# A change to a kernel

A Trainium2 kernel in raw Bass. Each change is traced through the code before it is run; then its result is given, and at the end why.

## The inputs

The reference program's inputs, by name, type and shape:

~~~text
x: float32 [8, 256, 128]
ctx_1024: float32 [8, 256, 128]
mask_BxS2_bf1: bool [8, 256]
L0_xattn_w_q: float32 [128, 128]
L0_xattn_w_k: float32 [128, 128]
L0_xattn_w_v: float32 [128, 128]
L0_xattn_w_o: float32 [128, 128]
L0_ffn_w_gate: int32 [384, 128]
L0_ffn_w_up: int32 [384, 128]
L0_ffn_w_down: int32 [128, 384]
~~~

## The kernel

This version passes the check below. Parts that the changes do not touch are left out, as marked.

~~~python
from contextlib import ExitStack
import concourse.bass as bass
from concourse import mybir
F32 = mybir.dt.float32
BF16 = mybir.dt.bfloat16
I32 = mybir.dt.int32
U8 = mybir.dt.uint8
ALU = mybir.AluOpType
ACT = mybir.ActivationFunctionType
AX = mybir.AxisListType
P = 128
HEADS = 16
DK = 8
PARTS = 3
PAIRS = ((0, 0), (0, 1), (0, 2), (1, 0), (1, 1), (2, 0))
MASK_ROW = DK * len(PAIRS)
MAX_ROWS = 96
SHIFT_ROW = 96
ROWS = SHIFT_ROW + 2
STAGES = 3
RING = 8
LANES = 4
VCOLS = 32
WEIGHT_SCALE = 1.0 / 127.0
EPS = 1e-5
ONES_PAIR = 1.0 + 0x3F80 / 2.0**23
class Step:
    def __init__(self, base, u, registers=None):
        self.base, self.u, self.registers = base, u, registers
    def count(self, c, unit=1):
        n = self.u + c + 1
        return (self.base + n) * unit if self.registers is None else self.registers[n, unit]
    def stage(self, c):
        return ((self.base if self.registers is None else 1) + self.u + c) % STAGES
PLACES = {}
def run_jobs(eng, jobs):
    for name, pos, cond, fn in sorted(jobs, key=lambda j: PLACES.get((eng, j[0]), j[1])):
        if cond:
            fn()
def build(nc, x, ctxT, mask, wqT, wkT, wvT, woT, wguT, wdT, out):
    B, S, D = x.shape
    TT = S // P
    HALF = HEADS // 2
    CH = wdT.shape[1]
    SCALE = float(DK) ** -0.5
    with ExitStack() as ctx:
        def sb(name, shape, dt):
            return ctx.enter_context(nc.sbuf_tensor(name, shape, dt))
        def bank(name):
            return ctx.enter_context(nc.psum_tensor(name, [P, 512], F32))
        def sem(name):
            return ctx.enter_context(nc.semaphore(name))
# ... lines 53 to 57 left out
        post_bank = pv_bank[1]
        chunk_bank = (pv_bank[0], bank_a, bank_b)
# ... lines 60 to 65 left out
        wgu_int = sb("wgu_int", [P, CH, 2, P], I32)
        wd_int = sb("wd_int", [P, CH, D], I32)
        wgu = sb("wgu", [P, CH, 2, P], F32)
        wd = sb("wd", [P, CH, D], F32)
# ... lines 70 to 73 left out
        x_in = sb("x_in", [P, STAGES, TT, D], F32)
# ... lines 75 to 92 left out
        max_t = [sb(f"max_t{g}", [2 * HALF, S], BF16) for g in range(2)]
        probs = sb("probs", [P, RING, TT, S], F32)
        pv_t = sb("pv_t", [P, 2, S], F32)
        recip = sb("recip", [P, 2 * TT, LANES, 2], F32)
        attn = sb("attn", [P, 2 * TT, 2, LANES, DK], F32)
        attn_t = sb("attn_t", [P, S], F32)
        x1 = sb("x1", [P, TT, D], F32)
        tanh = sb("tanh", [P, CH, S], F32)
        gated = sb("gated", [P, CH, S], F32)
        hidden = sb("hidden", [P, CH, S], F32)
        y = sb("y", [P, TT, D], F32)
        wk_in, wq_in, wv_in, wo_in, wgu_in, wd_in = (sem(f"{w}_in") for w in ("wk", "wq", "wv", "wo", "wgu", "wd"))
        mask_in, mask_row_in = sem("mask_in"), sem("mask_row_in")
        x_loaded, ctx_loaded, res_loaded = sem("x_loaded"), sem("ctx_loaded"), sem("res_loaded")
        k_spread, q_spread = sem("k_spread"), sem("q_spread")
        shift_spread = [sem(f"shift_spread{g}") for g in range(2)]
        stored = sem("stored")
        K_SPREAD, Q_SPREAD = 16 * (len(PAIRS) + 1), 16 * len(PAIRS)
        ident_zero, ident_ready = sem("ident_zero"), sem("ident_ready")
        ops_filled = [sem(f"ops_filled{i}") for i in range(STAGES)]
        k_filled, table_loaded = sem("k_filled"), sem("table_loaded")
        v_zero, v_filled, consts_ready = sem("v_zero"), sem("v_filled"), sem("consts_ready")
        mask_sub, mask_ready = sem("mask_sub"), sem("mask_ready")
        weights_ready = sem("weights_ready")
# ... lines 117 to 128 left out
        xn_t_ready = [sem("xn1_t_ready"), sem("xn2_t_ready")]
        pv_copied = [sem(f"pv_copied{g}") for g in range(2)]
# ... lines 131 to 142 left out
        y_done = sem("y_done")
# ... lines 144 to 147 left out
        block = ctx.enter_context(nc.Block())
        def wait(eng, s, n):
            if not isinstance(n, int) or n > 0:
                eng.wait_ge(s, n)
        def settle(eng):
            eng.wait_ge(consts_ready, 1)
        def steps(eng, step, *units):
            step(Step(0, 0), False, True, True, True)
            with eng.Fori(0, (B - 2) // STAGES) as i:
                registers = {(n, unit): eng.snap((i * STAGES + 1 + n) * unit)
                             for unit in units for n in range(STAGES + 3)}
                for value in registers.values():
                    eng.to_reg(value)
                for u in range(STAGES):
                    step(Step(i * STAGES + 1, u, registers), True, True, True, True)
            step(Step(B - 1, 0), True, True, False, False)
            step(Step(B, 0), True, False, False, False)
        @block.sync
        def _(sp):
            def load(at, c):
                b = at.base + at.u + c
                b = b if isinstance(b, int) else b & (B - 1)
                settle(sp)
                wait(sp, x_loaded, at.count(c - 1, 16))
                wait(sp, xn_done[0], at.count(c - STAGES))
                sp.dma_start(x_in[:, at.stage(c)], x[b].rearrange("(t p) d -> p t d", p=P)).then_inc(x_loaded, 16)
                settle(sp)
                wait(sp, ctx_loaded, at.count(c - 1, 16))
                wait(sp, v_proj, at.count(c - STAGES))
                sp.dma_start(ctx_t[:, at.stage(c)], ctxT[b]).then_inc(ctx_loaded, 16)
            def spread_k(at, c):
                b = at.base + at.u + c
                b = b if isinstance(b, int) else b & (B - 1)
                ops = k_ops[at.stage(c)]
                settle(sp)
                wait(sp, k_spread, at.count(c - 1, K_SPREAD))
                wait(sp, scores_ready[HEADS - 1], at.count(c - STAGES))
                wait(sp, k_part3, at.count(c))
                for n, (_, part) in enumerate(PAIRS):
                    sp.dma_start(ops[DK * n:DK * (n + 1)], k_parts[:, at.stage(c), part]).then_inc(k_spread, 16)
                sp.dma_start(ops[MASK_ROW:MASK_ROW + 1],
                             mask_row[0:1, bass.ds(b * S, S)].rearrange("o (n s) -> o n s", n=1)
                             .broadcast_to([1, HEADS, S])).then_inc(k_spread, 16)
            def spread_q(at, c):
                ops = q_ops[at.stage(c)]
                wait(sp, q_spread, at.count(c - 1, Q_SPREAD))
                wait(sp, q_part3, at.count(c))
                for n, (part, _) in enumerate(PAIRS):
                    sp.dma_start(ops[DK * n:DK * (n + 1)], q_parts[:, at.stage(c), part]).then_inc(q_spread, 16)
            def spread_shift(at, c, g):
                wait(sp, max_t_ready[g], at.count(c))
                sp.dma_start(q_ops[at.stage(c)][SHIFT_ROW:ROWS, HALF * g:HALF * (g + 1)],
                             max_t[g][:, :]).then_inc(shift_spread[g], 16)
            def spread_early(c, side, parts):
                for part in parts:
                    sp.wait_ge(((q_part1, q_part2, q_part3), (k_part1, k_part2, k_part3))[side][part], c + 1)
                    for n, pair in enumerate(PAIRS):
                        if pair[side] == part:
                            sp.dma_start((q_ops, k_ops)[side][c][DK * n:DK * (n + 1)],
                                         (q_parts, k_parts)[side][:, c, part])\
                                .then_inc((q_spread, k_spread)[side], 16)
            def spread_mask(c):
                sp.dma_start(k_ops[c][MASK_ROW:MASK_ROW + 1],
                             mask_row[0:1, c * S:(c + 1) * S].rearrange("o (n s) -> o n s", n=1)
                             .broadcast_to([1, HEADS, S])).then_inc(k_spread, 16)
            start = Step(0, 0)
            sp.dma_start(ctx_t[:, 0], ctxT[0]).then_inc(ctx_loaded, 16)
            sp.dma_start(x_in[:, 0], x[0].rearrange("(t p) d -> p t d", p=P)).then_inc(x_loaded, 16)
            sp.dma_start(wv[:, :], wvT).then_inc(wv_in, 16)
            sp.dma_start(mask_u8[:, :], mask).then_inc(mask_in, 16)
# ... lines 218 to 226 left out
            sp.wait_ge(ops_filled[1], 2)
            sp.wait_ge(k_spread, K_SPREAD)
            spread_early(1, 1, (0, 1, 2))
            spread_mask(1)
            sp.wait_ge(q_spread, Q_SPREAD)
            spread_early(1, 0, (0, 1, 2))
            spread_shift(start, 0, 0)
            sp.dma_start(wo[:, :], woT).then_inc(wo_in, 16)
            sp.dma_start(wgu_int[:, :, :, :], wguT).then_inc(wgu_in, 16)
            sp.dma_start(wd_int[:, :, :], wdT).then_inc(wd_in, 16)
            load(start, 2)
            sp.wait_ge(ops_filled[2], 2)
            def load_res(at):
                b = at.base + at.u
                settle(sp)
                wait(sp, res_loaded, at.count(-1, 16))
                sp.dma_start(x_res[:, at.stage(0)], x[b].rearrange("(t p) d -> p t d", p=P))\
                    .then_inc(res_loaded, 16)
            def store(at):
                b = at.base + at.u - 1
                settle(sp)
                wait(sp, y_done, at.count(-1))
                sp.dma_start(out[b].rearrange("(t p) d -> p t d", p=P), y[:, :, :]).then_inc(stored, 16)
                settle(sp)
                wait(sp, stored, at.count(-1, 16))
            def step(at, before, now, ahead, next2):
                jobs = [("shift1", 0, now, lambda: spread_shift(at, 0, 1)),
                    ("load", 1, next2, lambda: load(at, 3)),
                    ("spread_k", 2, next2, lambda: spread_k(at, 2)),
                    ("res", 3, now, lambda: load_res(at)),
                    ("spread_q", 4, next2, lambda: spread_q(at, 2)),
                    ("shift0", 5, ahead, lambda: spread_shift(at, 1, 0)),
                    ("store", 6, before, lambda: store(at))]
                run_jobs("sp", jobs)
            steps(sp, step, 1, 16, K_SPREAD, Q_SPREAD)
            sp.wait_ge(k_spread, (B + 1) * K_SPREAD)
            sp.wait_ge(q_spread, (B + 1) * Q_SPREAD)
            sp.wait_ge(x_loaded, (B + 2) * 16)
            sp.wait_ge(ctx_loaded, (B + 2) * 16)
        @block.tensor
        def _(pe):
            def project_k(at, c):
                wait(pe, ctx_loaded, at.count(c, 16))
                if c != 1:
                    wait(pe, v_ready, at.count(c - 1))
                pe.matmul(proj_bank[c][:, 0:S], wk[:, :], ctx_t[:, at.stage(c)], start=True, stop=True).then_inc(k_proj, 1)
            def turn_xn(at, c):
                wait(pe, xn_done[0], at.count(c))
                wait(pe, k_rest_done, at.count(c))
                for t in range(TT):
                    mm = pe.transpose(proj_bank[c][:, t * P:(t + 1) * P], xn[:, 0, t], ident[:, :])
                mm.then_inc(xn_turned[0], 1)
            def project_q(at, c):
                wait(pe, xn_t_ready[0], at.count(c))
                pe.matmul(proj_bank[c][:, 0:S], wq[:, :], xn_t[:, 0], start=True, stop=True).then_inc(q_proj, 1)
            def project_v(at, c):
                wait(pe, q_rest_done, at.count(c))
                for t in range(TT):
                    mm = pe.matmul(proj_bank[c][:, t * P:(t + 1) * P], ctx_t[:, at.stage(c), t * P:(t + 1) * P], wv[:, :],
                                   start=True, stop=True)
                mm.then_inc(v_proj, 1)
            def max_scores(at, c, k):
                if k == 0:
                    wait(pe, k_spread, at.count(c, K_SPREAD))
                    wait(pe, q_spread, at.count(c, Q_SPREAD))
                if k >= 2:
                    wait(pe, max_done[k - 2], at.count(c))
                else:
                    wait(pe, max_done[k + HEADS - 2], at.count(c - 1))
                for t in range(TT):
                    mm = pe.matmul(max_bank[k % 2][:, t * S:(t + 1) * S],
                                   q_ops[at.stage(c)][0:MAX_ROWS, k, t * P:(t + 1) * P],
                                   k_ops[at.stage(c)][0:MAX_ROWS, k, :], start=True, stop=True)
                mm.then_inc(max_scores_ready[k], 1)
            def turn_max(at, c, g):
                wait(pe, max_part2[g], at.count(c))
                if g == 1:
                    wait(pe, max_t_ready[0], at.count(c))
                turned = bank_a[:, :].bitcast(BF16)
                for t in range(TT):
                    mm = pe.transpose(turned[0:2 * HALF, t * P:(t + 1) * P],
                                      max_parts[:, g, t].rearrange("p i h -> p (i h)"), ident_bf[:, :])
                mm.then_inc(max_turned[g], 1)
            def scores(at, k):
                if k % HALF == 0:
                    wait(pe, shift_spread[k // HALF], at.count(0, 16))
                if k >= 2:
                    wait(pe, probs_ready[k - 2], at.count(0))
# ... lines 315 to 321 left out
            def times_v(at, c, quad):
                wait(pe, probs_ready[LANES * quad + LANES - 1], at.count(c))
                g, first = quad // 2, quad % 2 == 0
                if quad == 0:
                    wait(pe, v_ready, at.count(c))
                if first:
                    wait(pe, pv_copied[g], at.count(c - 1))
                for t in range(TT):
                    for lane in range(LANES):
                        k = LANES * quad + lane
                        mm = pe.matmul(pv_bank[g][VCOLS * lane:VCOLS * (lane + 1), 0:S],
                                       v_ops[at.stage(c)][:, t, k, :], probs[:, k % RING, t],
                                       start=first and t == 0, stop=not first and t == TT - 1)
                mm.then_inc(pv_done[quad], 1)
            def turn_pv(at):
                wait(pe, pv_copied[1], at.count(-1))
                for t in range(TT):
                    for g in range(2):
# ... lines 340 to 354 left out
            def turn_xn2(at):
                wait(pe, xn_done[1], at.count(-1))
                for t in range(TT):
                    mm = pe.transpose(post_bank[:, t * P:(t + 1) * P], xn[:, 1, t], ident[:, :])
                mm.then_inc(xn_turned[1], 1)
            def project_gate_up(at, n):
                wait(pe, xn_t_ready[1], at.count(-1))
                to = chunk_bank[n]
                for i in range(2):
                    mm = pe.matmul(to[:, i * S:(i + 1) * S], wgu[:, n, i], xn_t[:, 1], start=True, stop=True)
                mm.then_inc(gate_up[n], 1)
            def project_down(at, t):
                for n in range(CH):
                    if t == 0:
                        wait(pe, hidden_done[n], at.count(-1))
                    mm = pe.matmul(chunk_bank[0][:, t * P:(t + 1) * P], hidden[:, n, t * P:(t + 1) * P], wd[:, n],
                                   start=n == 0, stop=n == CH - 1)
                if t == TT - 1:
                    mm.then_inc(down_proj, 1)
            start = Step(0, 0)
            pe.wait_ge(wk_in, 16)
            project_k(start, 0)
            project_k(start, 1)
            pe.wait_ge(ident_ready, 2)
            turn_xn(start, 0)
            pe.wait_ge(wq_in, 16)
            project_q(start, 0)
            pe.wait_ge(wv_in, 16)
            project_v(start, 0)
            turn_xn(start, 1)
            project_q(start, 1)
            project_v(start, 1)
            for k in range(HEADS):
                max_scores(start, 0, k)
                if k == HALF + 1:
                    pe.wait_ge(v_ready, 2)
                    turn_max(start, 0, 0)
            pe.wait_ge(k_filled, STAGES)
            pe.wait_ge(wo_in, 16)
            pe.wait_ge(weights_ready, 2)
            def step(at, before, now, ahead, next2):
                def first_bank_a():
                    if before: wait(pe, hidden_done[1], at.count(-2)) if False else None
                def c_bank():
                    if now: wait(pe, pv_copied[0], at.count(0))
                    project_gate_up(at, 0)
                def c_bank1():
                    if ahead: wait(pe, max_t_ready[0], at.count(1))
                    project_gate_up(at, 1)
                def c_bank2():
                    if next2: wait(pe, v_ready, at.count(2))
                    project_gate_up(at, 2)
                jobs = [("scores%d" % k, k, now, lambda k=k: scores(at, k)) for k in range(HEADS)]
                jobs += [("max%d" % k, k + .02, ahead, lambda k=k: max_scores(at, 1, k)) for k in range(HEADS)]
                jobs += [("turn_max1", .1, now, lambda: turn_max(at, 0, 1)),
                    ("pv3", 1.1, before, lambda: times_v(at, -1, 3)),
                    ("project_k", 2.1, next2, lambda: project_k(at, 2)),
                    ("turn_pv", 3.1, before, lambda: turn_pv(at)),
                    ("turn_xn", 3.2, next2, lambda: turn_xn(at, 2)),
                    ("turn_attn", 5.1, before, lambda: turn_attn(at)),
                    ("pv0", 5.2, now, lambda: times_v(at, 0, 0)),
                    ("project_q", 5.3, next2, lambda: project_q(at, 2)),
                    ("project_attn", 6.1, before, lambda: project_attn(at)),
                    ("project_v", 7.1, next2, lambda: project_v(at, 2)),
                    ("pv1", 9.1, now, lambda: times_v(at, 0, 1)),
                    ("turn_max0", 9.2, ahead, lambda: (wait(pe, max_t_ready[1], at.count(0)), turn_max(at, 1, 0))),
                    ("turn_xn2", 10.1, before, lambda: turn_xn2(at)),
                    ("gu0", 11.1, before, c_bank), ("gu1", 12.1, before, c_bank1), ("gu2", 13.1, before, c_bank2),
                    ("pv2", 13.2, now, lambda: times_v(at, 0, 2)),
                    ("down0", 15.1, before, lambda: project_down(at, 0)),
                    ("down1", 15.2, before, lambda: project_down(at, 1))]
                run_jobs("pe", jobs)
            steps(pe, step, 1, 16, K_SPREAD, Q_SPREAD)
        @block.scalar
        def _(act):
            def part1_k(at, c):
                wait(act, k_proj, at.count(c))
                wait(act, k_spread, at.count(c - STAGES, K_SPREAD))
                act.activation(k_parts[:, at.stage(c), 0], proj_bank[c][:, 0:S], ACT.Copy).then_inc(k_part1, 1)
            def part2_k(at, c):
                wait(act, k_rest_done, at.count(c))
                act.activation(k_parts[:, at.stage(c), 1], k_rest[:, :], ACT.Copy).then_inc(k_part2, 1)
            def copy_xn_t(at, c, norm):
                wait(act, xn_turned[norm], at.count(c))
                act.activation(xn_t[:, norm], (post_bank if norm else proj_bank[c])[:, 0:S], ACT.Copy).then_inc(xn_t_ready[norm], 1)
            def part1_q(at, c):
                wait(act, q_proj, at.count(c))
                wait(act, q_spread, at.count(c - STAGES, Q_SPREAD))
                act.activation(q_parts[:, at.stage(c), 0], proj_bank[c][:, 0:S], ACT.Copy).then_inc(q_part1, 1)
            def part2_q(at, c):
                wait(act, q_rest_done, at.count(c))
                act.activation(q_parts[:, at.stage(c), 1], q_rest[:, :], ACT.Copy).then_inc(q_part2, 1)
            def place_v(at, c):
                wait(act, v_proj, at.count(c))
                wait(act, pv_done[3], at.count(c - STAGES))
                to = v_ops[at.stage(c)][:, :, :, :].rearrange("p t (g s l) c -> p (t g) s l c", g=2, s=2)
                of = proj_bank[c][:, 0:TT * D].rearrange("p (n s l d) -> p n s l d", s=2, l=LANES, d=DK)
# ... lines 452 to 454 left out
            def copy_max_t(at, c, g):
                wait(act, max_turned[g], at.count(c))
                act.activation(max_t[g][:, :], bank_a[:, :].bitcast(BF16)[0:2 * HALF, 0:S], ACT.Copy)\
                    .then_inc(max_t_ready[g], 1)
            def exp(at, k):
                if k % LANES == 0:
                    quad = k // LANES
                    if quad >= 2:
                        wait(act, pv_done[quad - 2], at.count(0))
                    else:
                        wait(act, pv_done[quad + 2], at.count(-1))
                wait(act, scores_ready[k], at.count(0))
                act.activation(probs[:, k % RING].rearrange("p t s -> p (t s)"), score_bank[k % 2][:, :], ACT.Exp,
                               scale=SCALE).then_inc(probs_ready[k], 1)
            def copy_pv(at, c, g):
                wait(act, pv_done[2 * g + 1], at.count(c))
                act.activation(pv_t[:, g], pv_bank[g][:, 0:S], ACT.Copy).then_inc(pv_copied[g], 1)
            def copy_attn_t(at):
                wait(act, attn_turned, at.count(-1))
                act.activation(attn_t[:, :], post_bank[:, 0:S], ACT.Copy).then_inc(attn_t_ready, 1)
            def gate_tanh(at, n):
                wait(act, gate_up[n], at.count(-1))
                act.activation(tanh[:, n], chunk_bank[n][:, 0:S], ACT.Tanh, scale=0.5 * WEIGHT_SCALE)\
                    .then_inc(tanh_ready[n], 1)
            def fill_shift(i):
                act.activation(k_ops[i][SHIFT_ROW:ROWS].rearrange("p h s -> p (h s)").bitcast(F32),
                               ident[SHIFT_ROW:ROWS, 0:1].broadcast_to([2, HEADS * S // 2]), ACT.Copy,
                               bias=ONES_PAIR, scale=0.0).then_inc(k_filled, 1)
            act.dma_start(wk[:, :], wkT).then_inc(wk_in, 16)
            act.dma_start(wq[:, :], wqT).then_inc(wq_in, 16)
            start = Step(0, 0)
            act.wait_ge(ident_ready, 1)
            act.activation(tanh[:, 0, 0:1], ident[:, 0:1], ACT.Exp).then_inc(table_loaded, 1)
            part1_k(start, 0)
            part2_k(start, 0)
            part1_k(start, 1)
            copy_xn_t(start, 0, 0)
            part1_q(start, 0)
            part2_q(start, 0)
            part2_k(start, 1)
            act.wait_ge(v_filled, 2)
            place_v(start, 0)
            copy_xn_t(start, 1, 0)
            part1_q(start, 1)
            part2_q(start, 1)
            act.wait_ge(v_filled, 4)
            place_v(start, 1)
            fill_shift(0)
            fill_shift(1)
            copy_max_t(start, 0, 0)
            fill_shift(2)
            act.wait_ge(v_filled, 2 * STAGES)
            act.wait_ge(wgu_in, 16)
            act.activation(wgu[:, :, :, :], wgu_int[:, :, :, :], ACT.Copy).then_inc(weights_ready, 1)
            act.wait_ge(wd_in, 16)
            act.activation(wd[:, :, :], wd_int[:, :, :], ACT.Copy).then_inc(weights_ready, 1)
            def step(at, before, now, ahead, next2):
                jobs = [("exp%d" % k, k, now, lambda k=k: exp(at, k)) for k in range(HEADS)]
                jobs += [("copy_max1", 1.1, now, lambda: copy_max_t(at, 0, 1)),
                    ("copy_pv1", 2.1, before, lambda: copy_pv(at, -1, 1)),
                    ("part1_k", 2.2, next2, lambda: part1_k(at, 2)),
                    ("part2_k", 3.1, next2, lambda: part2_k(at, 2)),
                    ("copy_xn", 4.1, next2, lambda: copy_xn_t(at, 2, 0)),
                    ("part1_q", 5.1, next2, lambda: part1_q(at, 2)),
                    ("copy_attn", 6.1, before, lambda: copy_attn_t(at)),
                    ("part2_q", 6.2, next2, lambda: part2_q(at, 2)),
                    ("place_v", 8.1, next2, lambda: place_v(at, 2)),
                    ("copy_max0", 10.1, ahead, lambda: copy_max_t(at, 1, 0)),
                    ("copy_pv0", 10.2, now, lambda: copy_pv(at, 0, 0)),
                    ("copy_xn2", 11.1, before, lambda: copy_xn_t(at, -1, 1)),
                    ("tanh0", 12.1, before, lambda: gate_tanh(at, 0)),
                    ("tanh1", 13.1, before, lambda: gate_tanh(at, 1)),
                    ("tanh2", 14.1, before, lambda: gate_tanh(at, 2))]
                run_jobs("act", jobs)
            steps(act, step, 1, K_SPREAD, Q_SPREAD)
        @block.vector
        def _(dve):
            def norm_stats(at, c, norm):
                if norm == 0:
                    wait(dve, x_loaded, at.count(c, 16))
                else:
                    wait(dve, x1_done, at.count(c))
                for t in range(TT):
                    of = x_in[:, at.stage(c), t] if norm == 0 else x1[:, t]
                    ins = dve.bn_stats(stats[:, norm, t], of)
                ins.then_inc(stats_done[norm], 1)
            def norm_moments(at, c, norm):
                settle(dve)
                wait(dve, stats_done[norm], at.count(c))
                if norm == 0:
                    wait(dve, xn_done[0], at.count(c - 1))
                for t in range(TT):
                    ins = dve.bn_aggr(moments[:, norm, t], stats[:, norm, t])
                ins.then_inc(moments_done[norm], 1)
            def add_eps(at, c, norm):
                settle(dve)
                wait(dve, moments_done[norm], at.count(c))
                dve.tensor_scalar(var_eps[:, norm], moments[:, norm, :, 1], EPS, None, ALU.add)\
                    .then_inc(var_done[norm], 1)
            def normalise_rows(at, c, norm):
                settle(dve)
                wait(dve, rstd_done[norm], at.count(c))
                if norm == 0:
                    wait(dve, xn_turned[0], at.count(c - 1))
                for t in range(TT):
                    of = x_in[:, at.stage(c), t] if norm == 0 else x1[:, t]
                    ins = dve.tensor_scalar(xn[:, norm, t], of, moments[:, norm, t, 0:1], rstd[:, norm, t:t + 1],
                                            ALU.subtract, ALU.mult)
                ins.then_inc(xn_done[norm], 1)
            def rest_k(at, c):
                wait(dve, k_part1, at.count(c))
                dve.tensor_tensor(k_rest[:, :], proj_bank[c][:, 0:S], k_parts[:, at.stage(c), 0], ALU.subtract).then_inc(k_rest_done, 1)
            def rest_q(at, c):
                wait(dve, q_part1, at.count(c))
                dve.tensor_tensor(q_rest[:, :], proj_bank[c][:, 0:S], q_parts[:, at.stage(c), 0], ALU.subtract).then_inc(q_rest_done, 1)
            def head_max(at, c, k):
                wait(dve, max_scores_ready[k], at.count(c))
                dve.tensor_reduce(neg_max[:, k // HALF, :, k % HALF],
                                  max_bank[k % 2][:, :].rearrange("p (t s) -> p t s", t=TT), AX.X, ALU.max,
                                  negate=True).then_inc(max_done[k], 1)
            def part1_max(at, c, g):
                wait(dve, max_done[HALF * g + HALF - 1], at.count(c))
                dve.tensor_copy(max_parts[:, g, :, 0], neg_max[:, g]).then_inc(max_part1[g], 1)
            def part2_max(at, c, g):
                wait(dve, max_part1[g], at.count(c))
                dve.tensor_tensor(max_parts[:, g, :, 1], neg_max[:, g], max_parts[:, g, :, 0], ALU.subtract)\
                    .then_inc(max_part2[g], 1)
# ... lines 582 to 585 left out
            def normalise(at):
                wait(dve, recip_done, at.count(-1))
                for s in range(2):
                    ins = dve.tensor_tensor(attn[:, :, s], turned[:, :, :, DK * s:DK * (s + 1)],
                                            recip[:, :, :, s:s + 1].broadcast_to([P, 2 * TT, LANES, DK]), ALU.mult)
                ins.then_inc(attn_done, 1)
            def residual(at):
                wait(dve, attn_proj, at.count(-1))
                wait(dve, res_loaded, at.count(-1, 16))
                dve.tensor_tensor(x1[:, :, :], post_bank[:, 0:TT * D].rearrange("p (t d) -> p t d", t=TT),
                                  x_res[:, at.stage(-1)], ALU.add).then_inc(x1_done, 1)
            def gate(at, n):
                both = chunk_bank[n]
                wait(dve, tanh_ready[n], at.count(-1))
                dve.scalar_tensor_tensor(out=gated[:, n], in0=tanh[:, n], scalar=1.0, in1=both[:, 0:S],
                                         op0=ALU.add, op1=ALU.mult).then_inc(gated_done[n], 1)
            def times_up(at, n):
                both = chunk_bank[n]
                wait(dve, gated_done[n], at.count(-1))
                dve.tensor_tensor(hidden[:, n], both[:, S:2 * S], gated[:, n], ALU.mult)\
                    .then_inc(hidden_done[n], 1)
            def output(at, last):
                if last:
                    wait(dve, stored, at.count(-2, 16))
                wait(dve, down_proj, at.count(-1))
                dve.scalar_tensor_tensor(out=y[:, :, :], in0=chunk_bank[0][:, 0:TT * D].rearrange("p (t d) -> p t d", t=TT),
                                         scalar=0.5 * WEIGHT_SCALE**3, in1=x1[:, :, :],
                                         op0=ALU.mult, op1=ALU.add).then_inc(y_done, 1)
            def fill_k(i):
                dve.memset(k_ops[i][0:MAX_ROWS].rearrange("p h s -> p (h s)").bitcast(F32), 0.0)\
                    .then_inc(ops_filled[i], 1)
            def last_part(rest, parts, ready, done, n):
                dve.wait_ge(ready, n + 1)
                dve.tensor_tensor(parts[:, n, 2], rest[:, :], parts[:, n, 1], ALU.subtract).then_inc(done, 1)
# ... lines 620 to 637 left out
            last_part(k_rest, k_parts, k_part2, k_part3, 1)
            normalise_rows(start, 1, 0)
            rest_q(start, 1)
            last_part(q_rest, q_parts, q_part2, q_part3, 1)
            for k in range(HEADS):
                head_max(start, 0, k)
                if k == HALF:
                    part1_max(start, 0, 0)
                if k == HALF + 1:
                    part2_max(start, 0, 0)
            def step(at, before, now, ahead, next2):
                jobs = [("max%d" % k, k, ahead, lambda k=k: head_max(at, 1, k)) for k in range(HEADS)]
                jobs += [("part1_max1", .1, now, lambda: part1_max(at, 0, 1)),
                    ("stats", .2, next2, lambda: norm_stats(at, 2, 0)),
                    ("part2_max1", .3, now, lambda: part2_max(at, 0, 1)),
                    ("moments", .4, next2, lambda: norm_moments(at, 2, 0)),
                    ("eps", 1.1, next2, lambda: add_eps(at, 2, 0)),
                    ("rest_k", 2.1, next2, lambda: rest_k(at, 2)),
                    ("recip", 4.1, before, lambda: reciprocals(at)),
                    ("norm", 5.1, before, lambda: normalise(at)),
                    ("rest_q", 6.1, next2, lambda: rest_q(at, 2)),
                    ("residual", 7.1, before, lambda: residual(at)),
                    ("stats2", 7.2, before, lambda: norm_stats(at, -1, 1)),
                    ("moments2", 7.3, before, lambda: norm_moments(at, -1, 1)),
                    ("eps2", 7.4, before, lambda: add_eps(at, -1, 1)),
                    ("norm2", 8.05, before, lambda: normalise_rows(at, -1, 1)),
                    ("part1_max0", 8.1, ahead, lambda: part1_max(at, 1, 0)),
                    ("part2_max0", 9.1, ahead, lambda: part2_max(at, 1, 0)),
                    ("gate0", 12.1, before, lambda: gate(at, 0)),
                    ("up0", 13.1, before, lambda: times_up(at, 0)),
                    ("gate1", 13.2, before, lambda: gate(at, 1)),
                    ("up1", 14.1, before, lambda: times_up(at, 1)),
                    ("gate2", 14.2, before, lambda: gate(at, 2)),
                    ("up2", 15.1, before, lambda: times_up(at, 2)),
                    ("output", 15.2, before, lambda: output(at, not now))]
                run_jobs("dve", jobs)
            steps(dve, step, 1, 16)
        @block.gpsimd
        def _(pool):
            def inverse_root(at, c, norm):
                wait(pool, var_done[norm], at.count(c))
                pool.tensor_tensor(rstd[:, norm], var_eps[:, norm], minus_half[:, :], ALU.pow)\
                    .then_inc(rstd_done[norm], 1)
            def normalise(at, c):
                settle(pool)
                wait(pool, rstd_done[0], at.count(c))
                wait(pool, xn_turned[0], at.count(c - 1))
                for t in range(TT):
                    ins = pool.tensor_scalar(xn[:, 0, t], x_in[:, at.stage(c), t], moments[:, 0, t, 0:1],
                                             rstd[:, 0, t:t + 1], ALU.subtract, ALU.mult)
                ins.then_inc(xn_done[0], 1)
            def last_part_k(at, c):
                wait(pool, k_part2, at.count(c))
                pool.tensor_tensor(k_parts[:, at.stage(c), 2], k_rest[:, :], k_parts[:, at.stage(c), 1], ALU.subtract).then_inc(k_part3, 1)
            def last_part_q(at, c):
                wait(pool, q_part2, at.count(c))
                pool.tensor_tensor(q_parts[:, at.stage(c), 2], q_rest[:, :], q_parts[:, at.stage(c), 1], ALU.subtract).then_inc(q_part3, 1)
            def fill_q(i):
                pool.memset(q_ops[i][0:MAX_ROWS].rearrange("p h s -> p (h s)").bitcast(F32), ONES_PAIR)\
                    .then_inc(ops_filled[i], 1)
            pool.memset(minus_half[:, :], -0.5).then_inc(consts_ready, 1)
            pool.memset(ident[:, :], 0.0).then_inc(ident_zero, 1)
            pool.memset(ident_bf[:, :], 0.0).then_inc(ident_zero, 1)
            pool.wait_ge(ident_zero, 2)
            for m in (ident, ident_bf):
                pool.affine_select(out=m[:, :], in_=m[:, :], compare_op=ALU.not_equal, fill=1.0, base=0,
                                   pattern=[[-1, P]], channel_multiplier=1).then_inc(ident_ready, 1)
            def fill_k(i):
                pool.memset(k_ops[i][0:MAX_ROWS].rearrange("p h s -> p (h s)").bitcast(F32), 0.0)\
                    .then_inc(ops_filled[i], 1)
            def fill_v(i):
                pool.memset(v_ops[i][:, :, :, :], 0.0).then_inc(v_zero, 1)
                pool.wait_ge(v_zero, i + 1)
                for s in range(2):
                    to = v_ops[i][:, :, :, :].rearrange("p t (g s l) c -> p (t g) s l c", g=2, s=2)
                    pool.memset(to[:, :, s, :, 2 * DK + s:2 * DK + s + 1], 1.0).then_inc(v_filled, 1)
            start = Step(0, 0)
            fill_q(0)
            pool.wait_ge(consts_ready, 1)
            inverse_root(start, 0, 0)
            fill_v(0)
            inverse_root(start, 1, 0)
            fill_k(1)
            fill_q(1)
            fill_v(1)
            fill_k(2)
            fill_q(2)
            fill_v(2)
            def step(at, before, now, ahead, next2):
                jobs = [("root", 0, next2, lambda: inverse_root(at, 2, 0)),
                    ("normalise", 1, next2, lambda: normalise(at, 2)),
                    ("last_k", 3, next2, lambda: last_part_k(at, 2)),
                    ("last_q", 6, next2, lambda: last_part_q(at, 2)),
                    ("root2", 8, before, lambda: inverse_root(at, -1, 1))]
                run_jobs("pool", jobs)
            steps(pool, step, 1)
INPUTS = ("x", "ctxT", "mask", "wqT", "wkT", "wvT", "woT", "wguT", "wdT")
def kernel(x, ctx_1024, mask_BxS2_bf1, L0_xattn_w_q, L0_xattn_w_k, L0_xattn_w_v, L0_xattn_w_o, L0_ffn_w_gate,
           L0_ffn_w_up, L0_ffn_w_down):
    import concourse.bacc as bacc
    import numpy as np
    from concourse.bass_utils import run_bass_kernel_spmd
    def by_place(w):
        w = np.asarray(w)
        return w.reshape(HEADS, DK, w.shape[1]).transpose(2, 1, 0).reshape(w.shape[1], HEADS * DK)
    ctx = np.asarray(ctx_1024)
    gate, up, down = (np.asarray(w) for w in (L0_ffn_w_gate, L0_ffn_w_up, L0_ffn_w_down))
# ... lines 745 to 758 left out
    aps = [nc.dram_tensor(name, arrays[name].shape, mybir.dt.from_np(arrays[name].dtype), kind="ExternalInput").ap()
           for name in INPUTS]
    out = nc.dram_tensor("out", arrays["x"].shape, F32, kind="ExternalOutput").ap()
# ... lines 762 to 765 left out
~~~

## The check

Each version is built for the chip and then run in the instruction-level simulator with its race detector on. The run must end, and the outputs must be finite and agree with the reference within bounds. A version can fail by a data race, a semaphore race, a deadlock, NaN or inf, wrong values, a read of memory that it has not written, or a refusal by the build. The simulator fills memory that was never written with NaN and refuses most reads of bytes that still belong to an earlier tile.

## Change 1, to the kernel above

~~~diff
--- before.py
+++ after.py
@@ -33,8 +33,8 @@
     def stage(self, c):
         return ((self.base if self.registers is None else 1) + self.u + c) % STAGES
 PLACES = {}
-def run_jobs(eng, jobs):
-    for name, pos, cond, fn in sorted(jobs, key=lambda j: PLACES.get((eng, j[0]), j[1])):
+def run_jobs(eng, jobs, phase):
+    for name, pos, cond, fn in sorted(jobs, key=lambda j: PLACES.get((eng, j[0], phase), PLACES.get((eng, j[0]), j[1]))):
         if cond:
             fn()
 def build(nc, x, ctxT, mask, wqT, wkT, wvT, woT, wguT, wdT, out):
@@ -96,11 +96,11 @@
         recip = sb("recip", [P, 2 * TT, LANES, 2], F32)
         attn = sb("attn", [P, 2 * TT, 2, LANES, DK], F32)
         attn_t = sb("attn_t", [P, S], F32)
-        x1 = sb("x1", [P, TT, D], F32)
+        x1 = sb("x1", [P, STAGES, TT, D], F32)
         tanh = sb("tanh", [P, CH, S], F32)
         gated = sb("gated", [P, CH, S], F32)
         hidden = sb("hidden", [P, CH, S], F32)
-        y = sb("y", [P, TT, D], F32)
+        y = sb("y", [P, STAGES, TT, D], F32)
         wk_in, wq_in, wv_in, wo_in, wgu_in, wd_in = (sem(f"{w}_in") for w in ("wk", "wq", "wv", "wo", "wgu", "wd"))
         mask_in, mask_row_in = sem("mask_in"), sem("mask_row_in")
         x_loaded, ctx_loaded, res_loaded = sem("x_loaded"), sem("ctx_loaded"), sem("res_loaded")
@@ -230,11 +230,11 @@
             spread_mask(1)
             sp.wait_ge(q_spread, Q_SPREAD)
             spread_early(1, 0, (0, 1, 2))
+            load(start, 2)
             spread_shift(start, 0, 0)
             sp.dma_start(wo[:, :], woT).then_inc(wo_in, 16)
             sp.dma_start(wgu_int[:, :, :, :], wguT).then_inc(wgu_in, 16)
             sp.dma_start(wd_int[:, :, :], wdT).then_inc(wd_in, 16)
-            load(start, 2)
             sp.wait_ge(ops_filled[2], 2)
             def load_res(at):
                 b = at.base + at.u
@@ -246,18 +246,20 @@
                 b = at.base + at.u - 1
                 settle(sp)
                 wait(sp, y_done, at.count(-1))
-                sp.dma_start(out[b].rearrange("(t p) d -> p t d", p=P), y[:, :, :]).then_inc(stored, 16)
+                sp.dma_start(out[b].rearrange("(t p) d -> p t d", p=P), y[:, at.stage(-1)]).then_inc(stored, 16)
                 settle(sp)
                 wait(sp, stored, at.count(-1, 16))
             def step(at, before, now, ahead, next2):
+                ffn, last, prev = before and (ahead or not now), not now, Step(B - 1, 0)
                 jobs = [("shift1", 0, now, lambda: spread_shift(at, 0, 1)),
                     ("load", 1, next2, lambda: load(at, 3)),
                     ("spread_k", 2, next2, lambda: spread_k(at, 2)),
                     ("res", 3, now, lambda: load_res(at)),
                     ("spread_q", 4, next2, lambda: spread_q(at, 2)),
                     ("shift0", 5, ahead, lambda: spread_shift(at, 1, 0)),
-                    ("store", 6, before, lambda: store(at))]
-                run_jobs("sp", jobs)
+                    ("store", 6, ffn, lambda: store(at))]
+                jobs += [("x_store", 5.5, last, lambda: store(prev))]
+                run_jobs("sp", jobs, "8" if not now else "7" if not ahead else "l")
             steps(sp, step, 1, 16, K_SPREAD, Q_SPREAD)
             sp.wait_ge(k_spread, (B + 1) * K_SPREAD)
             sp.wait_ge(q_spread, (B + 1) * Q_SPREAD)
@@ -326,6 +328,8 @@
                     wait(pe, v_ready, at.count(c))
                 if first:
                     wait(pe, pv_copied[g], at.count(c - 1))
+                if quad == 2:
+                    wait(pe, xn_t_ready[1], at.count(c - 1))
                 for t in range(TT):
                     for lane in range(LANES):
                         k = LANES * quad + lane
@@ -374,29 +378,30 @@
             start = Step(0, 0)
             pe.wait_ge(wk_in, 16)
             project_k(start, 0)
-            project_k(start, 1)
             pe.wait_ge(ident_ready, 2)
             turn_xn(start, 0)
+            project_k(start, 1)
             pe.wait_ge(wq_in, 16)
             project_q(start, 0)
             pe.wait_ge(wv_in, 16)
             project_v(start, 0)
             turn_xn(start, 1)
             project_q(start, 1)
-            project_v(start, 1)
             for k in range(HEADS):
                 max_scores(start, 0, k)
+                if k == 1:
+                    project_v(start, 1)
                 if k == HALF + 1:
                     pe.wait_ge(v_ready, 2)
                     turn_max(start, 0, 0)
-            pe.wait_ge(k_filled, STAGES)
-            pe.wait_ge(wo_in, 16)
-            pe.wait_ge(weights_ready, 2)
+            pe.wait_ge(k_filled, 1)
             def step(at, before, now, ahead, next2):
+                ffn, last, prev = before and (ahead or not now), not now, Step(B - 1, 0)
                 def first_bank_a():
                     if before: wait(pe, hidden_done[1], at.count(-2)) if False else None
                 def c_bank():
                     if now: wait(pe, pv_copied[0], at.count(0))
+                    else: wait(pe, y_done, B - 1)
                     project_gate_up(at, 0)
                 def c_bank1():
                     if ahead: wait(pe, max_t_ready[0], at.count(1))
@@ -419,11 +424,20 @@
                     ("pv1", 9.1, now, lambda: times_v(at, 0, 1)),
                     ("turn_max0", 9.2, ahead, lambda: (wait(pe, max_t_ready[1], at.count(0)), turn_max(at, 1, 0))),
                     ("turn_xn2", 10.1, before, lambda: turn_xn2(at)),
-                    ("gu0", 11.1, before, c_bank), ("gu1", 12.1, before, c_bank1), ("gu2", 13.1, before, c_bank2),
+                    ("gu0", 11.1, ffn, c_bank), ("gu1", 12.1, ffn, c_bank1), ("gu2", 13.1, ffn, c_bank2),
                     ("pv2", 13.2, now, lambda: times_v(at, 0, 2)),
-                    ("down0", 15.1, before, lambda: project_down(at, 0)),
-                    ("down1", 15.2, before, lambda: project_down(at, 1))]
-                run_jobs("pe", jobs)
+                    ("down0", 15.1, ffn, lambda: project_down(at, 0)),
+                    ("down1", 15.2, ffn, lambda: project_down(at, 1))]
+                jobs += [("x_gu0", 0.5, last, lambda: (wait(pe, pv_copied[0], B), project_gate_up(prev, 0))),
+                    ("x_gu1", 0.6, last, lambda: project_gate_up(prev, 1)),
+                    ("x_gu2", 0.7, last, lambda: project_gate_up(prev, 2)),
+                    ("x_down0", 3.3, last, lambda: project_down(prev, 0)),
+                    ("x_down1", 3.4, last, lambda: project_down(prev, 1))]
+                run_jobs("pe", jobs, "8" if not now else "7" if not ahead else "l")
+                if not before:
+                    pe.wait_ge(k_filled, STAGES)
+                    pe.wait_ge(wo_in, 16)
+                    pe.wait_ge(weights_ready, 2)
             steps(pe, step, 1, 16, K_SPREAD, Q_SPREAD)
         @block.scalar
         def _(act):
@@ -476,6 +490,12 @@
                 wait(act, gate_up[n], at.count(-1))
                 act.activation(tanh[:, n], chunk_bank[n][:, 0:S], ACT.Tanh, scale=0.5 * WEIGHT_SCALE)\
                     .then_inc(tanh_ready[n], 1)
+            def weights_gu():
+                act.wait_ge(wgu_in, 16)
+                act.activation(wgu[:, :, :, :], wgu_int[:, :, :, :], ACT.Copy).then_inc(weights_ready, 1)
+            def weights_d():
+                act.wait_ge(wd_in, 16)
+                act.activation(wd[:, :, :], wd_int[:, :, :], ACT.Copy).then_inc(weights_ready, 1)
             def fill_shift(i):
                 act.activation(k_ops[i][SHIFT_ROW:ROWS].rearrange("p h s -> p (h s)").bitcast(F32),
                                ident[SHIFT_ROW:ROWS, 0:1].broadcast_to([2, HEADS * S // 2]), ACT.Copy,
@@ -487,8 +507,8 @@
             act.activation(tanh[:, 0, 0:1], ident[:, 0:1], ACT.Exp).then_inc(table_loaded, 1)
             part1_k(start, 0)
             part2_k(start, 0)
+            copy_xn_t(start, 0, 0)
             part1_k(start, 1)
-            copy_xn_t(start, 0, 0)
             part1_q(start, 0)
             part2_q(start, 0)
             part2_k(start, 1)
@@ -502,13 +522,9 @@
             fill_shift(0)
             fill_shift(1)
             copy_max_t(start, 0, 0)
-            fill_shift(2)
             act.wait_ge(v_filled, 2 * STAGES)
-            act.wait_ge(wgu_in, 16)
-            act.activation(wgu[:, :, :, :], wgu_int[:, :, :, :], ACT.Copy).then_inc(weights_ready, 1)
-            act.wait_ge(wd_in, 16)
-            act.activation(wd[:, :, :], wd_int[:, :, :], ACT.Copy).then_inc(weights_ready, 1)
             def step(at, before, now, ahead, next2):
+                ffn, last, prev = before and (ahead or not now), not now, Step(B - 1, 0)
                 jobs = [("exp%d" % k, k, now, lambda k=k: exp(at, k)) for k in range(HEADS)]
                 jobs += [("copy_max1", 1.1, now, lambda: copy_max_t(at, 0, 1)),
                     ("copy_pv1", 2.1, before, lambda: copy_pv(at, -1, 1)),
@@ -522,10 +538,14 @@
                     ("copy_max0", 10.1, ahead, lambda: copy_max_t(at, 1, 0)),
                     ("copy_pv0", 10.2, now, lambda: copy_pv(at, 0, 0)),
                     ("copy_xn2", 11.1, before, lambda: copy_xn_t(at, -1, 1)),
-                    ("tanh0", 12.1, before, lambda: gate_tanh(at, 0)),
-                    ("tanh1", 13.1, before, lambda: gate_tanh(at, 1)),
-                    ("tanh2", 14.1, before, lambda: gate_tanh(at, 2))]
-                run_jobs("act", jobs)
+                    ("tanh0", 12.1, ffn, lambda: gate_tanh(at, 0)),
+                    ("tanh1", 13.1, ffn, lambda: gate_tanh(at, 1)),
+                    ("tanh2", 14.1, ffn, lambda: gate_tanh(at, 2))]
+                jobs += [("x_tanh%d" % n, 0.5 + .1 * n, last, lambda n=n: gate_tanh(prev, n)) for n in range(CH)]
+                jobs += [("fill2", 8.1, not before, lambda: fill_shift(2)),
+                    ("weights_gu", 10.11, not before, lambda: weights_gu()),
+                    ("weights_d", 12.11, not before, lambda: weights_d())]
+                run_jobs("act", jobs, "8" if not now else "7" if not ahead else "l")
             steps(act, step, 1, K_SPREAD, Q_SPREAD)
         @block.vector
         def _(dve):
@@ -535,7 +555,7 @@
                 else:
                     wait(dve, x1_done, at.count(c))
                 for t in range(TT):
-                    of = x_in[:, at.stage(c), t] if norm == 0 else x1[:, t]
+                    of = (x_in if norm == 0 else x1)[:, at.stage(c), t]
                     ins = dve.bn_stats(stats[:, norm, t], of)
                 ins.then_inc(stats_done[norm], 1)
             def norm_moments(at, c, norm):
@@ -557,7 +577,7 @@
                 if norm == 0:
                     wait(dve, xn_turned[0], at.count(c - 1))
                 for t in range(TT):
-                    of = x_in[:, at.stage(c), t] if norm == 0 else x1[:, t]
+                    of = (x_in if norm == 0 else x1)[:, at.stage(c), t]
                     ins = dve.tensor_scalar(xn[:, norm, t], of, moments[:, norm, t, 0:1], rstd[:, norm, t:t + 1],
                                             ALU.subtract, ALU.mult)
                 ins.then_inc(xn_done[norm], 1)
@@ -592,7 +612,7 @@
             def residual(at):
                 wait(dve, attn_proj, at.count(-1))
                 wait(dve, res_loaded, at.count(-1, 16))
-                dve.tensor_tensor(x1[:, :, :], post_bank[:, 0:TT * D].rearrange("p (t d) -> p t d", t=TT),
+                dve.tensor_tensor(x1[:, at.stage(-1)], post_bank[:, 0:TT * D].rearrange("p (t d) -> p t d", t=TT),
                                   x_res[:, at.stage(-1)], ALU.add).then_inc(x1_done, 1)
             def gate(at, n):
                 both = chunk_bank[n]
@@ -604,12 +624,10 @@
                 wait(dve, gated_done[n], at.count(-1))
                 dve.tensor_tensor(hidden[:, n], both[:, S:2 * S], gated[:, n], ALU.mult)\
                     .then_inc(hidden_done[n], 1)
-            def output(at, last):
-                if last:
-                    wait(dve, stored, at.count(-2, 16))
+            def output(at):
                 wait(dve, down_proj, at.count(-1))
-                dve.scalar_tensor_tensor(out=y[:, :, :], in0=chunk_bank[0][:, 0:TT * D].rearrange("p (t d) -> p t d", t=TT),
-                                         scalar=0.5 * WEIGHT_SCALE**3, in1=x1[:, :, :],
+                dve.scalar_tensor_tensor(out=y[:, at.stage(-1)], in0=chunk_bank[0][:, 0:TT * D].rearrange("p (t d) -> p t d", t=TT),
+                                         scalar=0.5 * WEIGHT_SCALE**3, in1=x1[:, at.stage(-1)],
                                          op0=ALU.mult, op1=ALU.add).then_inc(y_done, 1)
             def fill_k(i):
                 dve.memset(k_ops[i][0:MAX_ROWS].rearrange("p h s -> p (h s)").bitcast(F32), 0.0)\
@@ -641,11 +659,12 @@
             last_part(q_rest, q_parts, q_part2, q_part3, 1)
             for k in range(HEADS):
                 head_max(start, 0, k)
+                if k == HALF - 1:
+                    part1_max(start, 0, 0)
                 if k == HALF:
-                    part1_max(start, 0, 0)
-                if k == HALF + 1:
                     part2_max(start, 0, 0)
             def step(at, before, now, ahead, next2):
+                ffn, last, prev = before and (ahead or not now), not now, Step(B - 1, 0)
                 jobs = [("max%d" % k, k, ahead, lambda k=k: head_max(at, 1, k)) for k in range(HEADS)]
                 jobs += [("part1_max1", .1, now, lambda: part1_max(at, 0, 1)),
                     ("stats", .2, next2, lambda: norm_stats(at, 2, 0)),
@@ -663,14 +682,17 @@
                     ("norm2", 8.05, before, lambda: normalise_rows(at, -1, 1)),
                     ("part1_max0", 8.1, ahead, lambda: part1_max(at, 1, 0)),
                     ("part2_max0", 9.1, ahead, lambda: part2_max(at, 1, 0)),
-                    ("gate0", 12.1, before, lambda: gate(at, 0)),
-                    ("up0", 13.1, before, lambda: times_up(at, 0)),
-                    ("gate1", 13.2, before, lambda: gate(at, 1)),
-                    ("up1", 14.1, before, lambda: times_up(at, 1)),
-                    ("gate2", 14.2, before, lambda: gate(at, 2)),
-                    ("up2", 15.1, before, lambda: times_up(at, 2)),
-                    ("output", 15.2, before, lambda: output(at, not now))]
-                run_jobs("dve", jobs)
+                    ("gate0", 12.1, ffn, lambda: gate(at, 0)),
+                    ("up0", 13.1, ffn, lambda: times_up(at, 0)),
+                    ("gate1", 13.2, ffn, lambda: gate(at, 1)),
+                    ("up1", 14.1, ffn, lambda: times_up(at, 1)),
+                    ("gate2", 14.2, ffn, lambda: gate(at, 2)),
+                    ("up2", 15.1, ffn, lambda: times_up(at, 2)),
+                    ("output", 15.2, ffn, lambda: output(at))]
+                jobs += [("x_gate%d" % n, 1 + .2 * n, last, lambda n=n: gate(prev, n)) for n in range(CH)]
+                jobs += [("x_up%d" % n, 1.1 + .2 * n, last, lambda n=n: times_up(prev, n)) for n in range(CH)]
+                jobs += [("x_output", 4.5, last, lambda: output(prev))]
+                run_jobs("dve", jobs, "8" if not now else "7" if not ahead else "l")
             steps(dve, step, 1, 16)
         @block.gpsimd
         def _(pool):
@@ -724,12 +746,13 @@
             fill_q(2)
             fill_v(2)
             def step(at, before, now, ahead, next2):
+                ffn, last, prev = before and (ahead or not now), not now, Step(B - 1, 0)
                 jobs = [("root", 0, next2, lambda: inverse_root(at, 2, 0)),
                     ("normalise", 1, next2, lambda: normalise(at, 2)),
                     ("last_k", 3, next2, lambda: last_part_k(at, 2)),
                     ("last_q", 6, next2, lambda: last_part_q(at, 2)),
                     ("root2", 8, before, lambda: inverse_root(at, -1, 1))]
-                run_jobs("pool", jobs)
+                run_jobs("pool", jobs, "8" if not now else "7" if not ahead else "l")
             steps(pool, step, 1)
 INPUTS = ("x", "ctxT", "mask", "wqT", "wkT", "wvT", "woT", "wguT", "wdT")
 def kernel(x, ctx_1024, mask_BxS2_bf1, L0_xattn_w_q, L0_xattn_w_k, L0_xattn_w_v, L0_xattn_w_o, L0_ffn_w_gate,
~~~

### Trace

1. Hunks in order.
- `run_jobs` gains a phase key; `PLACES` stays empty.
- `x1` and `y` get a STAGES axis.
- SP: `load(start, 2)` moves ahead of `spread_shift(start, 0, 0)`; `store` reads `y[:, at.stage(-1)]`; `store` is gated by `ffn`; `x_store` is added.
- PE: quad 2 waits `xn_t_ready[1]`; `project_k(start, 1)` and `project_v(start, 1)` move later; the `k_filled`, `wo_in`, `weights_ready` waits move after step 0, `k_filled` 1 staying before it; x_gu and x_down jobs; `gu0` waits `y_done` in the last step.
- ACT: `copy_xn_t` and `part1_k(start, 1)` swap; `fill_shift(2)` and the weight copies become step-0 jobs; x_tanh jobs.
- DVE: staged `x1` and `y`; `output` loses its `stored` wait; part1 and part2 of the max come one head earlier; x_gate, x_up, x_output.
- Pool: the phase argument only.

2. Which FFN runs where? The loop with `(B - 2) // STAGES` trips and the mask `b & (B - 1)` fit B=8: steps 0, 1..6, 7, 8. `ffn` is `before and (ahead or not now)`: False in step 0, True in 1..6, False in 7 and True in 8. So image 6 is skipped in step 7, and `prev = Step(7, 0)` does it in step 8, with `prev.count(-1)` = 7. Image 7 follows in step 8 with count 8. Every image has one FFN.

3. Slots of `x1`. In the loop `stage(-1)` is (1+u-1)%3 = u for image 3i+u, which is image%3. Step 7 writes image 6 to slot 0; `x_output` reads `prev.stage(-1)` = 6%3 = 0. Step 8's `residual` writes slot 1 for image 7. `norm_stats` and `normalise_rows` with c=-1 use the same slot. The late reader of image 6 therefore survives.

4. Is `y` protected without `wait(dve, stored, ...)`? `x_output` writes slot 0, last stored for image 3 in step 4; `output` writes slot 1, last stored for image 4 in step 5. `store` ends with `wait(sp, stored, at.count(-1, 16))`, so SP finishes that DMA before the next step's `spread_shift(at, 0, 1)`. PE's `scores` waits on that semaphore, and DVE's wait on `down_proj` comes after it. Step 5's store precedes step 6's shift, so both slots are free.

5. Store counts. `x_store` (5.5) waits `y_done` 7, writes `out[6]`, and waits `stored` 112 = 7 times 16. `store` then waits `y_done` 8, writes `out[7]`, and waits 128. Step 7 stores nothing, so the counts agree.

6. Step 7, post_bank. With gu0 deferred, nothing old would hold `pv2` (start=True in pv_bank[1]) behind ACT's read of post_bank. The new `wait(pe, xn_t_ready[1], at.count(c - 1))` asks for 7. ACT's copy_xn2 (11.1) follows turn_xn2 (10.1), and `pv2` is at 13.2: ordered, no cycle. In the loop count(-1) has n=u, a key of the registers; in step 0 it is 0 and is skipped.

7. Step 8 banks. x_gu0 writes pv_bank[0] after `pv_copied[0]` 8, so ACT's read is over. x_gu1 writes bank_a, last read by step 7's `copy_max_t` g=1; PE had passed scores8 of step 7, which waits `shift_spread[1]`, issued after `max_t_ready[1]`. x_gu2 writes bank_b: step 6's gu2 waited `v_ready` 9, and its own readers ended at `hidden_done[2]`, which `project_down` waited. Step 7 has no next2 projection. These banks are free.

8. Second FFN over the first in step 8. x_down waits all three `hidden_done` at 7, which ends reads of gate/up banks. Then gu0 overwrites chunk_bank[0], which x_output reads: `else: wait(pe, y_done, B - 1)` is 7, exactly x_output. `tanh`, `gated` and `hidden` are rewritten only after `gate_up` 8, which PE raises after x_down; the Trainium skill says matmuls start and complete in program order. `xn_t[:, 1]` is rewritten after `xn_turned[1]` 8, after x_gu on PE.

9. Can `xn[:, 1]` be rewritten too early in step 8? `normalise_rows` has no `xn_turned[1]` wait. DVE's x_gate0 comes earlier and waits `tanh_ready[0]` 7, raised after PE's x_gu0, itself after step 7's turn_xn2. Closed.

10. Last-step cycle? PE: x_gu0..2, pv3, turn_pv, x_down0, x_down1, turn_attn and on. ACT: x_tanh0..2, copy_pv1, copy_attn. DVE: x_gate0, x_up0, .. x_up2, recip, x_output, norm. x_tanh needs only x_gu; copy_pv1 needs pv3; turn_pv needs copy_pv1; x_down needs x_up; recip needs earlier PE work; x_output needs x_down; `gu0` needs x_output. No back edge among the printed lines. The destination of turn_pv and `turned` is left out; a bank shared with chunk_bank[0] would matter, though the name `post_bank` and turn_pv's `pv_copied[1]` wait point elsewhere.

11. Startup on PE. turn_xn 0 needs xn_done 1 and k_rest_done 1; then project_k 1. ACT now does copy_xn 0 before part1_k 1, matching. DVE's order between `normalise_rows` 0 and `rest_k` 1 is left out; a `rest_k` 1 placed first would hang. `k_rest` is a single buffer, and ACT has `part2_k(start, 1)` after `part2_q(start, 0)`, which fits `rest_k` 1 coming late. Printed DVE lines, `last_part` k 1 then `normalise_rows` 1, show no cycle.

12. `project_v(start, 1)` after max_scores 0 and 1: it waits `q_rest_done` 2, raised before DVE's head_max loop. `max2` waits `max_done[0]`; DVE before head_max needs q_part2 2, and ACT's `place_v(start, 0)` before that needs v_proj 1, already issued. No cycle. `turn_max` still waits `v_ready` 2, after project_v at k=1.

13. Weights and shift rows. Step 0's `scores` read k_ops[0], whose rows 96..97 are the first fill: `k_filled` 1 suffices since ACT fills in order. Step 0's max matmuls read rows 0:96 only. `wo`, `wgu`, `wd` are first used in step 1, behind PE's moved waits. ACT's weights_gu at 10.11 waits a DMA that SP issued before its steps; SP's earlier shift waits only `max_t_ready[0]` 1, which ACT gives before its steps.

14. The earlier load writes slot 2 of x_in and ctx_t, never used before, behind `x_loaded` 32 and `ctx_loaded` 32. DVE's part1 at k=7 waits `max_done[7]`, just issued; part2 waits part1. Growth is 4 KiB per partition, small. Operand engines and memories are unchanged.

15. No fault was found in the printed lines. The riskiest new access is gu0 overwriting pv_bank[0] after x_down, closed by `wait(pe, y_done, B - 1)`; next is `pv2` over post_bank in step 7, closed by the `xn_t_ready[1]` wait. The residual doubt is the unseen DVE startup order. A pass is forecast.

Verdict before the run: it passes the check (chance of passing: 86 in 100).

### Result

The version passed the check.

## Why change 1 passed

A near version failed with a data race:

~~~text
PsumBankConflict: PSUM bank conflict (core 0): PE WRITE(pv_bank1) and the earlier Activation READ(pv_bank1) both use PSUM bank 5, partitions 0-31, and nothing orders them: the earlier instruction is Activation instruction #258 and engine PE is only synchronized with Activation instructions through #257.
Prior Instruction I-1821 : ACT Activation wait:S[xn2_turned]>=7 out=[dt.float32@xn_t_set+256:[[512, 128], [1, 256]]] in=[dt.float32@pv_bank1_set:[[512, 128], [1, 256]], 0, 1, 0] func=ActivationFunctionType.Copy  update:S[xn2_t_ready]++1
[cut]
~~~

From that version to this one:

~~~diff
--- before.py
+++ after.py
@@ -329,4 +329,6 @@
                 if first:
                     wait(pe, pv_copied[g], at.count(c - 1))
+                if quad == 2:
+                    wait(pe, xn_t_ready[1], at.count(c - 1))
                 for t in range(TT):
                     for lane in range(LANES):
@@ -400,4 +402,5 @@
                 def c_bank():
                     if now: wait(pe, pv_copied[0], at.count(0))
+                    else: wait(pe, y_done, B - 1)
                     project_gate_up(at, 0)
                 def c_bank1():
@@ -426,5 +429,5 @@
                     ("down0", 15.1, ffn, lambda: project_down(at, 0)),
                     ("down1", 15.2, ffn, lambda: project_down(at, 1))]
-                jobs += [("x_gu0", 0.5, last, lambda: project_gate_up(prev, 0)),
+                jobs += [("x_gu0", 0.5, last, lambda: (wait(pe, pv_copied[0], B), project_gate_up(prev, 0))),
                     ("x_gu1", 0.6, last, lambda: project_gate_up(prev, 1)),
                     ("x_gu2", 0.7, last, lambda: project_gate_up(prev, 2)),
~~~

The easiest place to break is `pv2` in step 7, where `ffn` is False because `ahead` is False and `now` is True. In the kernel before the change `gu0` (11.1) ran there before `pv2` (13.2), and its `wait(pe, xn_t_ready[1], at.count(-1))`, value 7, put PE behind ACT's `copy_xn2`. The change drops `gu0` from step 7, and that wait goes with it.

`post_bank = pv_bank[1]`, and quad 2 starts a new group in `pv_bank[1]`. The other waits of `pv2` do not cover the copy: `probs_ready[11]` comes from `exp11` at 11, while `copy_xn2` stands at 11.1, and `pv_copied[1]` 7 is older.

The added `if quad == 2:` wait asks for `at.count(c - 1)`, which is 7 in step 7, the increment made by that copy.

The near version lacks this wait. Its message names the ACT Copy with `S[xn2_turned]>=7` reading `pv_bank1`, and PE ordered only through #257, one before #258; #257 is likely `exp11`. The message does not print the PE instruction, but `pv2` fits.

The rule comes from the message and the Trainium skill's PSUM page: two engines on one bank and quadrant must be ordered. The near version on a chip: not run.

The trace in hindsight. The forecast was right. Step 6 decided it: it saw that deferring gu0 leaves `pv2` unordered against ACT's read of post_bank, and closed this with the `xn_t_ready[1]` wait at 7. The near run shows that race when the wait is missing. Step 15 ranks this access second.

Steps 10 and 11 left doubts on unprinted lines: the destination of turn_pv, `turned`, and DVE's startup order. Step 7 takes the layout of `proj_bank` for granted, which is also unprinted. The pass settles these for the simulated run, without showing the lines.

To carry over. When a job is moved out of one step of a pipeline, list the waits it carried and check which later writes on the same engine to a shared PSUM bank relied on them, especially in the step where the job no longer runs.
